# A change to a kernel

A Trainium2 kernel in raw Bass. Each change is traced through the code before it is run; then its result is given, and at the end why.

## The inputs

From the reference program:

~~~python
kernel_name = 'mk_gnn_resnorm_d1_gnn_r8_220b8f'
_drawn_inputs = setup_inputs
def setup_inputs(seed: int=0):
    np.random.seed(seed)
    _w = jnp.asarray
    def _rec_inputs():
        import jax
        import jax.numpy as jnp
        _gk = jax.random.key(seed)
        x = -0.0005121 + 1.001 * jax.random.normal(jax.random.fold_in(_gk, 1), (6250, 64), jnp.float32)
        _s = jax.random.randint(jax.random.fold_in(_gk, 2), (100000,), 0, 6250, jnp.int32)
        _d = jax.random.randint(jax.random.fold_in(_gk, 3), (100000,), 0, 6250, jnp.int32)
        _loop = jnp.arange(6250, dtype=jnp.int32)
        src = jnp.concatenate([_s, _d, _loop])
        dst = jnp.concatenate([_d, _s, _loop])
        _o = jnp.argsort(dst, stable=True)
        src = src[_o]
        dst = dst[_o]
        edge_attr_64 = -8.16379e-05 + 0.999858 * jax.random.normal(jax.random.fold_in(_gk, 11), (206250, 64), jnp.float32)
        return (x, src, dst, edge_attr_64)
    x, src, dst, edge_attr_64 = _rec_inputs()
    def _L0_gnn_setup():
        import jax, jax.numpy as jnp
        import numpy as np
        N = 6250
        EG = 200000
        IN = 64
        OUT = 64
        H = 4
        D = OUT // H
        key = jax.random.key(seed)
        ks = jax.random.split(key, 12)
        s = 1.0 / np.sqrt(IN)
        return {'x': jax.random.normal(ks[0], (N, IN), jnp.float32), 'edge_attr': jax.random.normal(ks[1], (EG, IN), jnp.float32), 'edge_index': jax.random.randint(ks[2], (2, EG), 0, N, jnp.int32), 'Wq': jax.random.uniform(ks[3], (OUT, IN), jnp.float32, -s, s), 'bq': jax.random.uniform(ks[4], (OUT,), jnp.float32, -s, s), 'Wk': jax.random.uniform(ks[5], (OUT, IN), jnp.float32, -s, s), 'bk': jax.random.uniform(ks[6], (OUT,), jnp.float32, -s, s), 'We': jax.random.uniform(ks[7], (OUT, IN), jnp.float32, -s, s), 'be': jax.random.uniform(ks[8], (OUT,), jnp.float32, -s, s), 'Wv': jax.random.uniform(ks[9], (OUT, IN), jnp.float32, -s, s), 'bv': jax.random.uniform(ks[10], (OUT,), jnp.float32, -s, s)}
    _L0_gnn_all = _L0_gnn_setup()
    _L0_gnn_in = {k: v for k, v in _L0_gnn_all.items() if k in ('Wq', 'bq', 'Wk', 'bk', 'We', 'be', 'Wv', 'bv')}
    del _L0_gnn_all
    return {'x': x, 'src': src, 'dst': dst, 'edge_attr_64': edge_attr_64, 'L0_gnn_Wq': _L0_gnn_in['Wq'], 'L0_gnn_bq': _L0_gnn_in['bq'], 'L0_gnn_Wk': _L0_gnn_in['Wk'], 'L0_gnn_bk': _L0_gnn_in['bk'], 'L0_gnn_We': _L0_gnn_in['We'], 'L0_gnn_be': _L0_gnn_in['be'], 'L0_gnn_Wv': _L0_gnn_in['Wv'], 'L0_gnn_bv': _L0_gnn_in['bv']}
def setup_inputs(seed=0):
    import zlib
    import numpy as np
    out = dict(_drawn_inputs(seed))
    spreads = {}
    factors = {'L0_gnn_bq': 2.919}
    for name, (base, spread) in spreads.items():
        noise = np.random.default_rng([zlib.crc32(name.encode()), seed]).standard_normal(out[name].shape)
        drawn = base * np.exp(spread * noise) if base else spread * noise
        out[name] = jnp.asarray(drawn.astype(out[name].dtype))
    for name, factor in factors.items():
        out[name] = (out[name] * factor).astype(out[name].dtype)
    return out
~~~

## The kernel

This version passes the check below. Lines that stand in the diff are not repeated here, as marked.

~~~python
from contextlib import ExitStack
import concourse.bass as bass
from concourse import mybir
F32 = mybir.dt.float32
BF16 = mybir.dt.bfloat16
I32 = mybir.dt.int32
ALU = mybir.AluOpType
ACT = mybir.ActivationFunctionType
AX_X = mybir.AxisListType.X
ds = bass.ds
P = 128
N = 6250
E = 206250
F = 64
H = 4
D = F // H
CLIP = 5.0
EPS = 1e-5
W = 64
T = 8
PAIRS = T // 2
TILES = -(-E // P)
# ... lines 23 to 28 stand in the diff
PASSES = -(-NPAD // W)
BASE_MAX = NPAD - W
CH = 7
CHUNKS = NT // CH
# ... lines 33 to 39 stand in the diff
            return ctx.enter_context(nc.sbuf_tensor(name, shape, dt))
        def ps(name, shape, dt):
            return ctx.enter_context(nc.psum_tensor(name, shape, dt))
        def sem(name):
            return ctx.enter_context(nc.semaphore(name))
        kv_table = nc.dram_tensor("kv_table", [NPAD, 2 * F], F32, kind="Internal").ap()
        q_table = nc.dram_tensor("q_table", [NPAD, 3 * F], BF16, kind="Internal").ap()
        xT_sb = sb("xT_sb", [F + 1, NPAD], F32)
        w_sb = sb("w_sb", [F + 1, 3 * F], F32)
# ... lines 49 to 55 stand in the diff
        dst_rel = sb("dst_rel", [P, G, T], F32)
        first_i = sb("first_i", [P, G], I32)
        base_f = sb("base_f", [P, G], F32)
        base_i = sb("base_i", [P, G], I32)
        limits = sb("limits", [P, 2], F32)
        limits_all = sb("limits_all", [P, 2], F32)
        flags = sb("flags", [P, 4], F32)
        passes_i = sb("passes_i", [P, 1], I32)
# ... lines 64 to 69 stand in the diff
        idx = sb("idx", [P, SLOTS, T], I32)
        kv = sb("kv", [P, SLOTS, T, 2 * F], F32)
        attr_sb = sb("attr_sb", [P, SLOTS, PAIRS * P], F32)
        q_win = sb("q_win", [P, SLOTS, 2, 3, F], BF16)
        onehot = sb("onehot", [P, 2, T, W], F32)
        onehot_t = sb("onehot_t", [P, PAIRS, P], BF16)
        kq = sb("kq", [P, T, F], F32)
        kqe = sb("kqe", [P, T, F], F32)
# ... lines 78 to 89 stand in the diff
        rstd = sb("rstd", [P, NT], F32)
        ee_ps = [ps(f"ee_ps{i}", [P, T, F], F32) for i in range(2)]
        qe_ps = [ps(f"qe_ps{i}", [P, T, F], F32) for i in range(2)]
        oht_ps = ps("oht_ps", [P, PAIRS, P], F32)
        sum_ps = ps("sum_ps", [P, 4, P], F32)
        iota_bank = ps("iota_bank", [P, 512], F32)
        exp_bank = ps("exp_bank", [P, 512], F32)
        iota_ps = iota_bank[:, 0:W]
        p_ps = exp_bank[:, 0:T * H]
        kv_banks = [ee_ps[0], ee_ps[1], qe_ps[0], qe_ps[1]]
        q_banks = [oht_ps, sum_ps]
        def bank(b, n):
            return b[:].rearrange("p a b -> p (a b)")[:, 0:n]
        w_loaded = sem("w_loaded")
        x_loaded = [sem(f"x_loaded{i}") for i in range(CHUNKS)]
# ... lines 105 to 111 stand in the diff
        iota_set = sem("iota_set")
        wq_scaled = sem("wq_scaled")
        kv_computed = sem("kv_computed")
        kv_staged = sem("kv_staged")
        q_computed = sem("q_computed")
        q_part0 = sem("q_part0")
        q_rested = sem("q_rested")
        q_part1 = sem("q_part1")
        q_staged = sem("q_staged")
        kv_stored = sem("kv_stored")
        q_stored = sem("q_stored")
# ... lines 123 to 136 stand in the diff
        q_loaded = [sem(f"q_loaded{j}") for j in range(SLOTS)]
        kv_gathered = [sem(f"kv_gathered{j}") for j in range(SLOTS)]
        slot_ready = sem("slot_ready")
        gathers_begun = sem("gathers_begun")
        onehot_made = sem("onehot_made")
        ee_made = sem("ee_made")
        onehot_turned = sem("onehot_turned")
        onehot_t_made = sem("onehot_t_made")
        qe_made = sem("qe_made")
        kq_made = sem("kq_made")
        kqe_made = sem("kqe_made")
        score_summed = sem("score_summed")
        score_clipped = sem("score_clipped")
        exp_made = sem("exp_made")
        msg_made = sem("msg_made")
        sums_made = sem("sums_made")
        acc_added = sem("acc_added")
# ... lines 154 to 159 stand in the diff
                sp.dma_start(w_sb[:, :], w_kvq).then_inc(w_loaded, 16)
# ... lines 161 to 189 stand in the diff
                pool.memset(we_sb[:, :], 0.0).then_inc(consts_zeroed, 1)
                pool.memset(be_sb[:, :, :], 0.0).then_inc(consts_zeroed, 1)
                pool.memset(q_win[:, :, :, :, :], 0.0).then_inc(consts_zeroed, 1)
                pool.memset(ones[:, :], 1.0).then_inc(consts_zeroed, 1)
                pool.memset(ident[:, :], 0.0).then_inc(ident_zeroed, 1)
                pool.wait_ge(ident_zeroed, 1)
# ... lines 196 to 205 stand in the diff
                for c in range(CHUNKS):
                    pe.wait_ge(x_loaded[c], 16)
                    if c >= 2:
                        pe.wait_ge(kv_staged, 2 * (c - 1))
                    for k in range(CH):
                        t = c * CH + k
                        b = kv_banks[2 * (c % 2) + k // 4]
                        mm = pe.matmul(bank(b, 512)[:, (k % 4) * 2 * F:(k % 4 + 1) * 2 * F],
                                       xT_sb[:, t * P:(t + 1) * P], w_sb[:, 0:2 * F], start=True, stop=True)
                        if k == 3 or k == CH - 1:
                            mm.then_inc(kv_computed, 1)
                pe.wait_ge(wq_scaled, 1)
                for c in range(CHUNKS):
                    if c >= 2:
                        pe.wait_ge(q_rested, c - 1)
                    for k in range(CH):
                        t = c * CH + k
                        mm = pe.matmul(bank(q_banks[c % 2], 512)[:, k * F:(k + 1) * F],
                                       xT_sb[:, t * P:(t + 1) * P], w_sb[:, 2 * F:3 * F], start=True, stop=True)
# ... lines 225 to 230 stand in the diff
                        a = c * CH + 4 * half
                        act.copy(kv_stage[:, a:a + n, :],
                                 bank(kv_banks[2 * (c % 2) + half], n * 2 * F)
                                 .rearrange("p (t f) -> p t f", f=2 * F)).then_inc(kv_staged, 1)
                for c in range(CHUNKS):
                    cols = slice(c * CH, (c + 1) * CH)
                    act.wait_ge(q_computed, c + 1)
                    act.copy(q_stage[:, cols, 0, :], bank(q_banks[c % 2], CH * F)
                             .rearrange("p (t f) -> p t f", f=F)).then_inc(q_part0, 1)
                    act.wait_ge(q_rested, c + 1)
                    act.copy(q_stage[:, cols, 1, :], q_rest[:, c % 2, :, :]).then_inc(q_part1, 1)
            @block.vector
            def _(dve):
                dve.wait_ge(w_loaded, 16)
                dve.tensor_scalar(w_sb[:, 2 * F:3 * F], w_sb[:, 2 * F:3 * F], float(D) ** -0.5, None,
                                  ALU.mult).then_inc(wq_scaled, 1)
                dve.wait_ge(iota_set, 1)
# ... lines 248 to 259 stand in the diff
                dve.wait_ge(limits_joined, 1)
# ... lines 261 to 277 stand in the diff
                    dve.tensor_tensor(q_rest[:, c % 2, :, :],
                                      bank(q_banks[c % 2], CH * F).rearrange("p (t f) -> p t f", f=F),
                                      q_stage[:, cols, 0, :], ALU.subtract).then_inc(q_rested, 1)
                    dve.wait_ge(q_part1, c + 1)
# ... lines 282 to 291 stand in the diff
                        n = pairs_of(g) * P
                        sp.dma_start(attr_sb[:, slot, 0:n], attr[ds(g, 1), :, 0:n].rearrange("o p n -> (o p) n"))\
                          .then_inc(attr_loaded[slot], 16)
                        base = sp.value_load(base_i[0:1, ds(g, 1)], min_val=0, max_val=BASE_MAX)
                        rows = q_table[ds(base, W), :].rearrange("n (s f) -> n s f", s=3)
                        sp.dma_start(q_win[0:W, slot, 0, :, :], rows).then_inc(q_loaded[slot], 16)
                        sp.dma_start(q_win[W:2 * W, slot, 1, :, :], rows).then_inc(q_loaded[slot], 16)
                    def load_next(g, slot):
                        sp.wait_ge(ee_made, g - SLOTS + 1)
                        sp.wait_ge(qe_made, g - SLOTS + 1)
                        load(g, slot)
                    for j in range(SLOTS):
                        load(j, j)
                    with sp.Fori(0, ITERS - 1) as i:
                        for j in range(SLOTS):
                            load_next(i * SLOTS + (SLOTS + j), j)
                    for g in range(ITERS * SLOTS, G):
# ... lines 309 to 327 stand in the diff
                        n = pairs_of(g)
                        pe.wait_ge(attr_loaded[slot], 16 * (turn + 1))
                        ee = bank(ee_ps[slot % 2], n * P)
                        pe.matmul(ee, ones[:, :], be_sb[:, 0:2 * n, :].rearrange("p t f -> p (t f)"),
                                  start=True, stop=False)
                        for k in range(n):
                            mm = pe.matmul(ee[:, k * P:(k + 1) * P], attr_sb[:, slot, k * P:(k + 1) * P],
                                           we_sb[:, :], start=False, stop=(k == n - 1))
                        mm.then_inc(ee_made, 1)
                        pe.wait_ge(onehot_made, g + 1)
                        for k in range(n):
                            mm = pe.transpose(oht_ps[:, k, :],
                                              onehot[:, slot % 2, 2 * k:2 * k + 2, :].rearrange("p t w -> p (t w)"),
                                              ident[:, :])
                        mm.then_inc(onehot_turned, 1)
                    def fetch_q(g, slot, turn):
                        n = pairs_of(g)
                        pe.wait_ge(q_loaded[slot], 32 * (turn + 1))
                        pe.wait_ge(onehot_t_made, g + 1)
                        for k in range(n):
                            for s in range(3):
                                mm = pe.matmul(bank(qe_ps[slot % 2], n * P)[:, k * P:(k + 1) * P],
                                               onehot_t[:, k, :], q_win[:, slot, :, s, :],
                                               start=(s == 0), stop=(s == 2))
                        mm.then_inc(qe_made, 1)
                    def sum_messages(g, slot):
                        n = pairs_of(g)
                        pe.wait_ge(msg_made, g + 1)
                        for k in range(n):
                            mm = pe.matmul(sum_ps[:, slot % 2, :],
                                           msg[:, slot % 2, 2 * k:2 * k + 2, :].rearrange("p t f -> p (t f)"),
                                           onehot[:, slot % 2, 2 * k:2 * k + 2, :].rearrange("p t w -> p (t w)"),
                                           start=(k == 0), stop=(k == n - 1))
                        mm.then_inc(sums_made, 1)
                    def step(g, slot, ahead, ahead_slot, ahead_turn):
                        if ahead is not None:
                            edges_and_onehot(ahead, ahead_slot, ahead_turn)
                        sum_messages(g, slot)
                        if ahead is not None:
                            fetch_q(ahead, ahead_slot, ahead_turn)
                    edges_and_onehot(0, 0, 0)
                    fetch_q(0, 0, 0)
                    with pe.Fori(0, ITERS) as i:
                        for j in range(SLOTS):
                            step(i * SLOTS + j, j, i * SLOTS + (j + 1), (j + 1) % SLOTS, i + (j + 1) // SLOTS)
                    for g in range(ITERS * SLOTS, G):
                        a = g + 1 if g + 1 < G else None
                        step(g, g % SLOTS, a, (g + 1) % SLOTS, (g + 1) // SLOTS)
                @block.scalar
                def _(act):
                    def keep_onehot(g):
                        n = pairs_of(g)
                        act.wait_ge(onehot_turned, g + 1)
                        act.copy(onehot_t[:, 0:n, :], oht_ps[:, 0:n, :]).then_inc(onehot_t_made, 1)
                    def step(g, ahead):
                        n = 2 * pairs_of(g) * H
                        act.wait_ge(score_clipped, g + 1)
                        act.activation(p_ps[:, 0:n], score_c[:, 0:n], ACT.Exp).then_inc(exp_made, 1)
                        if ahead is not None:
                            keep_onehot(ahead)
                    keep_onehot(0)
                    with act.Fori(0, ITERS) as i:
                        for j in range(SLOTS):
                            step(i * SLOTS + j, i * SLOTS + (j + 1))
                    for g in range(ITERS * SLOTS, G):
# ... lines 393 to 400 stand in the diff
                                          iota_ps.unsqueeze(1).to_broadcast([P, n, W]),
                                          dst_rel[:, ds(g, 1), 0:n].rearrange("p o t -> p (o t)")
                                          .unsqueeze(2).to_broadcast([P, n, W]),
                                          ALU.is_equal).then_inc(onehot_made, 1)
                    def step(g, slot, turn, ahead, next_indices):
                        n = 2 * pairs_of(g)
                        dve.wait_ge(kv_gathered[slot], 16 * T * (turn + 1) if n == T else 16 * (T * turn + n))
                        dve.wait_ge(qe_made, g + 1)
                        dve.tensor_tensor(kq[:, 0:n, :], kv[:, slot, 0:n, 0:F], qe_ps[slot % 2][:, 0:n, :],
                                          ALU.mult).then_inc(kq_made, 1)
                        dve.wait_ge(kq_made, g + 1)
                        dve.wait_ge(ee_made, g + 1)
                        dve.tensor_tensor(kqe[:, 0:n, :], kq[:, 0:n, :], ee_ps[slot % 2][:, 0:n, :],
                                          ALU.mult).then_inc(kqe_made, 1)
                        dve.wait_ge(kqe_made, g + 1)
                        dve.tensor_reduce(score[:, 0:n * H],
                                          kqe[:, 0:n, :].rearrange("p t (h d) -> p (t h) d", d=D),
                                          AX_X, ALU.add).then_inc(score_summed, 1)
                        dve.wait_ge(score_summed, g + 1)
                        dve.tensor_scalar(score_c[:, 0:n * H], score[:, 0:n * H], -CLIP, CLIP,
                                          ALU.max, ALU.min).then_inc(score_clipped, 1)
                        if ahead is not None:
                            make_onehot(ahead, (slot + 1) % SLOTS)
                        dve.wait_ge(exp_made, g + 1)
                        dve.tensor_tensor(msg[:, slot % 2, 0:n, :].rearrange("p t (h d) -> p t h d", d=D),
                                          kv[:, slot, 0:n, F:2 * F].rearrange("p t (h d) -> p t h d", d=D),
                                          p_ps[:, 0:n * H].rearrange("p (t h) -> p t h", h=H)
                                          .unsqueeze(3).to_broadcast([P, n, H, D]),
# ... lines 429 to 435 stand in the diff
                        dve.tensor_tensor(acc[0:F, nodes], acc[0:F, nodes], sum_ps[0:F, slot % 2, 0:W], ALU.add)
# ... lines 437 to 444 stand in the diff
                            step(i * SLOTS + j, j, i, i * SLOTS + (j + 1), i * SLOTS + (SLOTS + j))
                    for g in range(ITERS * SLOTS, G):
# ... lines 447 to 508 stand in the diff
                    cols = slice(c * CH, (c + 1) * CH)
                    sp.wait_ge(y_done, c + 1)
                    sp.dma_start(out[:, cols, :], y_sb[:, cols, :]).then_inc(y_stored, 16)
                sp.wait_ge(y_stored, 16 * CHUNKS)
def kernel(x, src, dst, edge_attr_64, L0_gnn_Wq, L0_gnn_bq, L0_gnn_Wk, L0_gnn_bk, L0_gnn_We, L0_gnn_be,
           L0_gnn_Wv, L0_gnn_bv):
    import numpy as np
    import concourse.bacc as bacc
    from concourse.bass_utils import run_bass_kernel_spmd
# ... lines 518 to 527 stand in the diff
        padded = np.full(groups * T * P, fill, a.dtype)
        padded[:E] = a
        return np.ascontiguousarray(padded.reshape(groups * T, P).T)
    src_tab = by_tile(src, 0, GPAD)
    dst_tab = by_tile(dst, N, G).reshape(P, G, T)
    dst_first = np.ascontiguousarray(np.broadcast_to(dst[::T * P][None, :], (P, G)))
    attr = np.zeros((G * T * P, F), edge_attr.dtype)
# ... lines 535 to 541 stand in the diff
    nc = bacc.Bacc("TRN2", target_bir_lowering=False, num_devices=1)
    args = [nc.dram_tensor(name, a.shape, mybir.dt.from_np(a.dtype), kind="ExternalInput").ap()
            for name, a in arrays.items()]
    out = nc.dram_tensor("out", (P, NT, F), F32, kind="ExternalOutput").ap()
    gnn_kernel(nc, *args, out)
    r = run_bass_kernel_spmd(nc, [arrays], core_ids=[0])
    return r.results[0]["out"].reshape(NPAD, F)[:N]
~~~

## The check

Each version is built for the chip and then run in the instruction-level simulator with its race detector on. The run must end, and the outputs must be finite and agree with the reference within bounds. A version can fail by a data race, a semaphore race, a deadlock, NaN or inf, wrong values, a read of memory that it has not written, or a refusal by the build. The simulator fills memory that was never written with NaN and refuses most reads of bytes that still belong to an earlier tile. The race detector takes semaphore waits and drains, with what follows from them, as order. Queue order serves between TensorE's matmuls and transposes, except in the row-tile case below; on another engine it does not order a compute instruction's write after an earlier compute instruction's read, whatever the distance. It also counts as data races, when nothing orders them, two engines on one PSUM bank and 32-partition quadrant, reads included; two matmuls from different row tiles of one tiling mode into one bank and quadrant; and two Pool instructions in which different Q7 cores both read or both write the same 16 partitions, the cores being counted from each operand's start partition. A wait on an engine's compute instruction covers its earlier compute instructions. Most reads of SBUF or PSUM bytes last written under another tensor's name are refused, padding included.

## Change 1, to the kernel above

~~~diff
--- before.py
+++ after.py
@@ -23,6 +23,7 @@
 G = -(-TILES // T)
 LAST_PAIRS = (TILES - (G - 1) * T + 1) // 2
 SLOTS = 4
+EARLY = 3
 ITERS = (G - 1) // SLOTS
 NT = -(-N // P)
 NPAD = NT * P
@@ -33,7 +34,7 @@
 GPAD = (ITERS + 2) * SLOTS
 assert CHUNKS * CH == NT and PASSES * W == NPAD and N < NPAD
 assert ITERS * SLOTS < G <= GPAD and TILES % 2 == 0
-def gnn_kernel(nc, xT, x_nodes, w_kvq, We_t, be_row, src_tab, dst_tab, dst_first, attr, out):
+def gnn_kernel(nc, xT, x_by_node, w_kvq, We_t, be_row, src_tab, dst_tab, dst_first, attr, out):
     ctx = ExitStack()
     with ctx:
         def sb(name, shape, dt):
@@ -49,7 +50,6 @@
         kv_stage = sb("kv_stage", [P, NT, 2 * F], F32)
         q_stage = sb("q_stage", [P, NT, 3, F], BF16)
         q_rest = sb("q_rest", [P, 2, CH, F], F32)
-        x_sb = sb("x_sb", [P, NT, F], F32)
         acc = sb("acc", [P, NPAD], F32)
         src_sb = sb("src_sb", [P, GPAD * T], I32)
         dst_i = sb("dst_i", [P, G, T], I32)
@@ -64,6 +64,7 @@
         iota_i = sb("iota_i", [P, W], I32)
         ident = sb("ident", [P, P], F32)
         fold = sb("fold", [P, F], F32)
+        fold_c = sb("fold_c", [P, F], F32)
         ones = sb("ones", [P, P], F32)
         be_sb = sb("be_sb", [P, T, F], F32)
         we_sb = sb("we_sb", [P, 2 * F], F32)
@@ -78,12 +79,8 @@
         score = sb("score", [P, T * H], F32)
         score_c = sb("score_c", [P, T * H], F32)
         msg = sb("msg", [P, 2, T, F], F32)
-        h_sb = kv_stage[:, :, 0:F]
-        c_sb = kv_stage[:, :, F:2 * F]
         sq_sb = sb("sq_sb", [P, 2, CH, F], F32)
         y_sb = sb("y_sb", [P, NT, F], F32)
-        mean = sb("mean", [P, NT], F32)
-        neg_mean = sb("neg_mean", [P, NT], F32)
         var = sb("var", [P, NT], F32)
         var_e = sb("var_e", [P, NT], F32)
         std = sb("std", [P, NT], F32)
@@ -105,7 +102,9 @@
         dst_loaded = sem("dst_loaded")
         src_loaded = sem("src_loaded")
         we_loaded = sem("we_loaded")
-        xn_loaded = sem("xn_loaded")
+        acc_loaded = sem("acc_loaded")
+        acc_zeroed = sem("acc_zeroed")
+        idx_set = sem("idx_set")
         consts_zeroed = sem("consts_zeroed")
         ident_zeroed = sem("ident_zeroed")
         ident_set = sem("ident_set")
@@ -123,14 +122,12 @@
         dst_step = sem("dst_step")
         limits_set = sem("limits_set")
         limits_joined = sem("limits_joined")
-        wv_turned = sem("wv_turned")
-        h_added = sem("h_added")
-        mean_step = sem("mean_step")
-        centered = sem("centered")
+        h_centered = sem("h_centered")
         squared = sem("squared")
         var_summed = sem("var_summed")
-        std_step = sem("std_step")
+        eps_added = sem("eps_added")
         std_rooted = sem("std_rooted")
+        rstd_made = sem("rstd_made")
         y_done = sem("y_done")
         y_stored = sem("y_stored")
         attr_loaded = [sem(f"attr_loaded{j}") for j in range(SLOTS)]
@@ -154,6 +151,16 @@
         window_moved = sem("window_moved")
         pass_sems = range(attr_loaded[0].num, window_moved.num + 1)
         assert len(pass_sems) == 3 * SLOTS + 16
+        def pairs_of(g):
+            return LAST_PAIRS if isinstance(g, int) and g == G - 1 else PAIRS
+        def gather(pool, g, slot):
+            for t in range(2 * pairs_of(g)):
+                pool.indirect_dma_start(
+                    out=kv[:, slot, t, :], out_offset=None, in_=kv_table,
+                    in_offset=bass.IndirectOffsetOnAxis(ap=idx[:, slot, t:t + 1], axis=0))\
+                    .then_inc(kv_gathered[slot], 16)
+        def copy_indices(dve, g, slot):
+            return dve.tensor_copy(idx[:, slot, :], src_sb[:, ds(g * T, T)])
         with nc.Block() as block:
             @block.sync
             def _(sp):
@@ -161,29 +168,20 @@
                 for c in range(CHUNKS):
                     cols = slice(c * CH * P, (c + 1) * CH * P)
                     sp.dma_start(xT_sb[:, cols], xT[:, cols]).then_inc(x_loaded[c], 16)
-                sp.dma_start(dst_i[:, :, :], dst_tab).then_inc(dst_loaded, 16)
-                sp.dma_start(first_i[:, :], dst_first).then_inc(dst_loaded, 16)
-                sp.dma_start(src_sb[:, :], src_tab).then_inc(src_loaded, 16)
-                sp.wait_ge(consts_zeroed, 4)
-                sp.dma_start(we_sb[0:F, 0:F], We_t).then_inc(we_loaded, 16)
-                sp.dma_start(we_sb[F:2 * F, F:2 * F], We_t).then_inc(we_loaded, 16)
-                for t in range(T):
-                    sp.dma_start(be_sb[0:1, t, :], be_row).then_inc(we_loaded, 16)
-                sp.dma_start(x_sb[:, :, :], x_nodes).then_inc(xn_loaded, 16)
                 kv_rows = kv_table.rearrange("(p t) f -> p t f", t=NT)
                 q_rows = q_table.rearrange("(p t) (s f) -> p t s f", t=NT, s=3)
                 for c in range(CHUNKS):
                     sp.wait_ge(kv_staged, 2 * (c + 1))
                     sp.dma_start(kv_rows[:, c * CH:(c + 1) * CH, :],
                                  kv_stage[:, c * CH:(c + 1) * CH, :]).then_inc(kv_stored, 16)
+                sp.wait_ge(acc_zeroed, 1)
+                sp.dma_start(acc[0:F, :], x_by_node).then_inc(acc_loaded, 16)
                 for c in range(CHUNKS):
                     sp.wait_ge(q_staged, c + 1)
                     sp.dma_start(q_rows[:, c * CH:(c + 1) * CH, :, :],
                                  q_stage[:, c * CH:(c + 1) * CH, :, :]).then_inc(q_stored, 16)
-                sp.wait_ge(src_loaded, 16)
-                sp.wait_ge(we_loaded, 16 * (2 + T))
-                sp.wait_ge(xn_loaded, 16)
-                sp.wait_ge(kv_stored, 16 * CHUNKS)
+                sp.wait_ge(we_loaded, 16 * 3)
+                sp.wait_ge(acc_loaded, 16)
                 sp.wait_ge(q_stored, 16 * CHUNKS)
             @block.gpsimd
             def _(pool):
@@ -196,10 +194,14 @@
                 pool.affine_select(out=ident[:, :], in_=ident[:, :], compare_op=ALU.not_equal, fill=1.0,
                                    base=0, pattern=[[-1, P]], channel_multiplier=1).then_inc(ident_set, 1)
                 pool.iota(iota_i[:, :], pattern=[[1, W]], base=0, channel_multiplier=0).then_inc(iota_set, 1)
-                pool.memset(acc[:, :], 0.0).then_inc(consts_zeroed, 1)
+                pool.memset(acc[:, :], 0.0).then_inc(acc_zeroed, 1)
                 pool.wait_ge(limits_set, 2)
                 pool.partition_all_reduce(limits_all[:, :], limits[:, :], P,
                                           bass.bass_isa.ReduceOp.max).then_inc(limits_joined, 1)
+                pool.wait_ge(idx_set, SLOTS)
+                pool.wait_ge(kv_stored, 16 * CHUNKS)
+                for g in range(EARLY):
+                    gather(pool, g, g)
             @block.tensor
             def _(pe):
                 pe.wait_ge(w_loaded, 16)
@@ -225,6 +227,13 @@
                     mm.then_inc(q_computed, 1)
             @block.scalar
             def _(act):
+                act.dma_start(dst_i[:, :, :], dst_tab).then_inc(dst_loaded, 16)
+                act.dma_start(first_i[:, :], dst_first).then_inc(dst_loaded, 16)
+                act.dma_start(src_sb[:, :], src_tab).then_inc(src_loaded, 16)
+                act.wait_ge(consts_zeroed, 4)
+                act.dma_start(we_sb[0:F, 0:F], We_t).then_inc(we_loaded, 16)
+                act.dma_start(we_sb[F:2 * F, F:2 * F], We_t).then_inc(we_loaded, 16)
+                act.dma_start(be_sb[0:1, :, :], be_row.unsqueeze(1).to_broadcast([1, T, F])).then_inc(we_loaded, 16)
                 for c in range(CHUNKS):
                     for half, n in ((0, 4), (1, CH - 4)):
                         act.wait_ge(kv_computed, 2 * c + half + 1)
@@ -248,12 +257,17 @@
                 dve.tensor_copy(iota_ps, iota_i[:, :]).then_inc(dst_step, 1)
                 dve.wait_ge(ident_set, 1)
                 dve.tensor_tensor(fold[:, :], ident[:, 0:F], ident[:, F:2 * F], ALU.add).then_inc(dst_step, 1)
+                dve.wait_ge(dst_step, 2)
+                dve.tensor_scalar(fold_c[:, :], fold[:, :], -1.0 / F, None, ALU.add).then_inc(dst_step, 1)
+                dve.wait_ge(src_loaded, 16)
+                for j in range(SLOTS):
+                    copy_indices(dve, j, j).then_inc(idx_set, 1)
                 dve.wait_ge(dst_loaded, 32)
                 dve.tensor_scalar(base_f[:, :], first_i[:, :], float(BASE_MAX), None, ALU.min).then_inc(dst_step, 1)
-                dve.wait_ge(dst_step, 3)
+                dve.wait_ge(dst_step, 4)
                 base_b = base_f[:, :].unsqueeze(2).to_broadcast([P, G, T])
                 dve.tensor_tensor(dst_rel[:, :, :], dst_i[:, :, :], base_b, ALU.subtract).then_inc(dst_step, 1)
-                dve.wait_ge(dst_step, 4)
+                dve.wait_ge(dst_step, 5)
                 rel = dst_rel[:, :, :].rearrange("p g t -> p (g t)")
                 dve.tensor_reduce(limits[:, 0:1], rel, AX_X, ALU.max).then_inc(limits_set, 1)
                 dve.tensor_reduce(limits[:, 1:2], rel, AX_X, ALU.min, negate=True).then_inc(limits_set, 1)
@@ -261,17 +275,17 @@
                 dve.tensor_scalar(flags[:, 0:1], limits_all[:, 0:1], float(W - 1), None, ALU.is_gt)\
                    .then_inc(dst_step, 1)
                 dve.tensor_scalar(flags[:, 1:2], limits_all[:, 1:2], 0.0, None, ALU.is_gt).then_inc(dst_step, 1)
-                dve.wait_ge(dst_step, 6)
+                dve.wait_ge(dst_step, 7)
                 dve.tensor_tensor(flags[:, 2:3], flags[:, 0:1], flags[:, 1:2], ALU.max).then_inc(dst_step, 1)
-                dve.wait_ge(dst_step, 7)
+                dve.wait_ge(dst_step, 8)
                 dve.tensor_scalar(flags[:, 3:4], flags[:, 2:3], -1.0, 1.0, ALU.mult, ALU.add).then_inc(dst_step, 1)
                 dve.tensor_scalar(passes_i[:, :], flags[:, 2:3], float(PASSES - 1), 1.0, ALU.mult, ALU.add)\
                    .then_inc(dst_step, 1)
-                dve.wait_ge(dst_step, 9)
+                dve.wait_ge(dst_step, 10)
                 dve.tensor_scalar(base_i[:, :], base_f[:, :], flags[:, 3:4], None, ALU.mult).then_inc(dst_step, 1)
                 dve.scalar_tensor_tensor(out=dst_rel[:, :, :], in0=base_b, scalar=flags[:, 2:3],
                                          in1=dst_rel[:, :, :], op0=ALU.mult, op1=ALU.add).then_inc(dst_step, 1)
-                dve.wait_ge(dst_step, 11)
+                dve.wait_ge(dst_step, 12)
                 for c in range(CHUNKS):
                     cols = slice(c * CH, (c + 1) * CH)
                     dve.wait_ge(q_part0, c + 1)
@@ -282,10 +296,8 @@
                     dve.tensor_tensor(q_stage[:, cols, 2, :], q_rest[:, c % 2, :, :],
                                       q_stage[:, cols, 1, :], ALU.subtract).then_inc(q_staged, 1)
         passes = nc.values_load(passes_i[0:1, 0:1], min_val=1, max_val=PASSES)
-        with nc.Fori(0, passes):
+        with nc.Fori(0, passes) as this_pass:
             with nc.Block() as block:
-                def pairs_of(g):
-                    return LAST_PAIRS if isinstance(g, int) and g == G - 1 else PAIRS
                 @block.sync
                 def _(sp):
                     def load(g, slot):
@@ -309,19 +321,20 @@
                         load_next(g, g % SLOTS)
                 @block.gpsimd
                 def _(pool):
-                    def gather(g, slot):
-                        pool.wait_ge(slot_ready, g + 1)
+                    def gather_next(g, slot):
+                        pool.wait_ge(slot_ready, g - SLOTS + 1)
                         pool.sem_inc(gathers_begun, 1)
-                        for t in range(2 * pairs_of(g)):
-                            pool.indirect_dma_start(
-                                out=kv[:, slot, t, :], out_offset=None, in_=kv_table,
-                                in_offset=bass.IndirectOffsetOnAxis(ap=idx[:, slot, t:t + 1], axis=0))\
-                                .then_inc(kv_gathered[slot], 16)
-                    with pool.Fori(0, ITERS) as i:
+                        gather(pool, g, slot)
+                    with pool.If(this_pass > 0):
+                        for g in range(EARLY):
+                            gather(pool, g, g)
+                    for g in range(EARLY, SLOTS):
+                        gather(pool, g, g)
+                    with pool.Fori(0, ITERS - 1) as i:
                         for j in range(SLOTS):
-                            gather(i * SLOTS + j, j)
+                            gather_next(i * SLOTS + (SLOTS + j), j)
                     for g in range(ITERS * SLOTS, G):
-                        gather(g, g % SLOTS)
+                        gather_next(g, g % SLOTS)
                 @block.tensor
                 def _(pe):
                     def edges_and_onehot(g, slot, turn):
@@ -393,8 +406,6 @@
                         step(g, g + 1 if g + 1 < G else None)
                 @block.vector
                 def _(dve):
-                    def copy_indices(g, slot):
-                        dve.tensor_copy(idx[:, slot, :], src_sb[:, ds(g * T, T)]).then_inc(slot_ready, 1)
                     def make_onehot(g, slot):
                         n = 2 * pairs_of(g)
                         dve.tensor_tensor(onehot[:, slot % 2, 0:n, :],
@@ -429,7 +440,7 @@
                                           ALU.mult).then_inc(msg_made, 1)
                         if next_indices is not None:
                             dve.wait_ge(msg_made, g + 1)
-                            copy_indices(next_indices, slot)
+                            copy_indices(dve, next_indices, slot).then_inc(slot_ready, 1)
                         base = dve.value_load(base_i[0:1, ds(g, 1)], min_val=0, max_val=BASE_MAX)
                         nodes = ds(base, W)
                         dve.wait_ge(sums_made, g + 1)
@@ -437,8 +448,6 @@
                         dve.tensor_tensor(acc[F:2 * F, nodes], acc[F:2 * F, nodes],
                                           sum_ps[F:2 * F, slot % 2, W:2 * W], ALU.add).then_inc(acc_added, 1)
                         dve.wait_ge(acc_added, g + 1)
-                    for j in range(SLOTS):
-                        copy_indices(j, j)
                     make_onehot(0, 0)
                     with dve.Fori(0, ITERS) as i:
                         for j in range(SLOTS):
@@ -447,62 +456,55 @@
                         step(g, g % SLOTS, g // SLOTS, g + 1 if g + 1 < G else None, None)
                     dve.tensor_scalar(iota_ps, iota_ps, float(W), None, ALU.add).then_inc(window_moved, 1)
                     dve.tensor_scalar(base_i[:, :], base_i[:, :], float(W), None, ALU.add).then_inc(window_moved, 1)
-                    dve.wait_ge(window_moved, 2)
+                    for j in range(SLOTS):
+                        copy_indices(dve, j, j).then_inc(window_moved, 1)
+                    dve.wait_ge(window_moved, 2 + SLOTS)
             nc.all_engine_barrier(sems_to_clear=pass_sems)
         with nc.Block() as block:
-            last_banks = [ee_ps[0], ee_ps[1], qe_ps[0], qe_ps[1]]
+            h_banks = [bank(b, CH * F).rearrange("p (t f) -> p t f", f=F) for b in (
+                ee_ps[0], ee_ps[1], qe_ps[0], qe_ps[1], oht_ps, sum_ps, exp_bank)]
+            assert len(h_banks) == CHUNKS
             @block.tensor
             def _(pe):
                 for c in range(CHUNKS):
-                    if c >= len(last_banks):
-                        pe.wait_ge(h_added, c - len(last_banks) + 1)
                     for k in range(CH):
-                        mm = pe.matmul(bank(last_banks[c % 4], 512)[:, k * F:(k + 1) * F],
-                                       acc[:, c * CH + k:NPAD:NT], fold[:, :], start=True, stop=True)
-                    mm.then_inc(wv_turned, 1)
+                        mm = pe.matmul(h_banks[c][:, k, :], acc[:, c * CH + k:NPAD:NT], fold_c[:, :],
+                                       start=True, stop=True)
+                    mm.then_inc(h_centered, 1)
+            @block.scalar
+            def _(act):
+                def square(c):
+                    act.wait_ge(h_centered, c + 1)
+                    if c >= 2:
+                        act.wait_ge(var_summed, c - 1)
+                    act.activation(sq_sb[:, c % 2, :, :], h_banks[c], ACT.Square).then_inc(squared, 1)
+                square(0)
+                for c in range(CHUNKS):
+                    if c + 1 < CHUNKS:
+                        square(c + 1)
+                    act.wait_ge(eps_added, c + 1)
+                    act.activation(std[:, c * CH:(c + 1) * CH], var_e[:, c * CH:(c + 1) * CH], ACT.Sqrt)\
+                       .then_inc(std_rooted, 1)
             @block.vector
             def _(dve):
-                for c in range(CHUNKS):
+                def variance(c):
                     cols = slice(c * CH, (c + 1) * CH)
-                    dve.wait_ge(wv_turned, c + 1)
-                    dve.tensor_tensor(h_sb[:, cols, :], bank(last_banks[c % 4], CH * F)
-                                      .rearrange("p (t f) -> p t f", f=F), x_sb[:, cols, :],
-                                      ALU.add).then_inc(h_added, 1)
-                    dve.wait_ge(h_added, c + 1)
-                    dve.tensor_reduce(mean[:, cols], h_sb[:, cols, :], AX_X, ALU.add).then_inc(mean_step, 1)
-                    dve.wait_ge(mean_step, 2 * c + 1)
-                    dve.tensor_scalar(neg_mean[:, cols], mean[:, cols], -1.0 / F, None, ALU.mult).then_inc(mean_step, 1)
-                    dve.wait_ge(mean_step, 2 * c + 2)
-                    dve.tensor_tensor(c_sb[:, cols, :], h_sb[:, cols, :],
-                                      neg_mean[:, cols].unsqueeze(2).to_broadcast([P, CH, F]),
-                                      ALU.add).then_inc(centered, 1)
-                    if c >= 1:
-                        dve.wait_ge(squared, c)
-                        dve.tensor_reduce(var[:, (c - 1) * CH:c * CH], sq_sb[:, (c - 1) % 2, :, :], AX_X, ALU.add)\
-                           .then_inc(var_summed, 1)
-                dve.wait_ge(squared, CHUNKS)
-                dve.tensor_reduce(var[:, (CHUNKS - 1) * CH:NT], sq_sb[:, (CHUNKS - 1) % 2, :, :], AX_X, ALU.add)\
-                   .then_inc(var_summed, 1)
-                dve.wait_ge(var_summed, CHUNKS)
-                dve.tensor_scalar(var_e[:, :], var[:, :], 1.0 / F, EPS, ALU.mult, ALU.add).then_inc(std_step, 1)
-                dve.wait_ge(std_rooted, 1)
-                dve.reciprocal(rstd[:, :], std[:, :]).then_inc(std_step, 1)
-                dve.wait_ge(std_step, 2)
+                    dve.wait_ge(squared, c + 1)
+                    dve.tensor_reduce(var[:, cols], sq_sb[:, c % 2, :, :], AX_X, ALU.add).then_inc(var_summed, 1)
+                    dve.wait_ge(var_summed, c + 1)
+                    dve.tensor_scalar(var_e[:, cols], var[:, cols], 1.0 / F, EPS, ALU.mult, ALU.add)\
+                       .then_inc(eps_added, 1)
+                variance(0)
                 for c in range(CHUNKS):
                     cols = slice(c * CH, (c + 1) * CH)
-                    dve.tensor_tensor(y_sb[:, cols, :], c_sb[:, cols, :],
+                    if c + 1 < CHUNKS:
+                        variance(c + 1)
+                    dve.wait_ge(std_rooted, c + 1)
+                    dve.reciprocal(rstd[:, cols], std[:, cols]).then_inc(rstd_made, 1)
+                    dve.wait_ge(rstd_made, c + 1)
+                    dve.tensor_tensor(y_sb[:, cols, :], h_banks[c],
                                       rstd[:, cols].unsqueeze(2).to_broadcast([P, CH, F]),
                                       ALU.mult).then_inc(y_done, 1)
-            @block.scalar
-            def _(act):
-                for c in range(CHUNKS):
-                    cols = slice(c * CH, (c + 1) * CH)
-                    act.wait_ge(centered, c + 1)
-                    if c >= 2:
-                        act.wait_ge(var_summed, c - 1)
-                    act.activation(sq_sb[:, c % 2, :, :], c_sb[:, cols, :], ACT.Square).then_inc(squared, 1)
-                act.wait_ge(std_step, 1)
-                act.activation(std[:, :], var_e[:, :], ACT.Sqrt).then_inc(std_rooted, 1)
             @block.sync
             def _(sp):
                 for c in range(CHUNKS):
@@ -518,10 +520,10 @@
     x, src, dst, edge_attr = (np.asarray(a) for a in (x, src, dst, edge_attr_64))
     Wq, bq, Wk, bk, We, be, Wv, bv = (np.asarray(a) for a in (
         L0_gnn_Wq, L0_gnn_bq, L0_gnn_Wk, L0_gnn_bk, L0_gnn_We, L0_gnn_be, L0_gnn_Wv, L0_gnn_bv))
-    x_nodes = np.zeros((NPAD, F), x.dtype)
-    x_nodes[:N] = x
-    x_nodes = x_nodes.reshape(P, NT, F)
-    xT = np.ascontiguousarray(x_nodes.transpose(2, 1, 0)).reshape(F, NPAD)
+    x_padded = np.zeros((NPAD, F), x.dtype)
+    x_padded[:N] = x
+    x_by_node = np.ascontiguousarray(x_padded.T)
+    xT = np.ascontiguousarray(x_padded.reshape(P, NT, F).transpose(2, 1, 0)).reshape(F, NPAD)
     xT = np.concatenate([xT, np.ones((1, NPAD), x.dtype)], 0)
     w_kvq = np.concatenate([np.concatenate([Wk.T, Wv.T, Wq.T], 1), np.concatenate([bk, bv, bq])[None]], 0)
     def by_tile(a, fill, groups):
@@ -535,7 +537,7 @@
     attr[:E] = edge_attr
     attr = np.ascontiguousarray(attr.reshape(G, PAIRS, 2, P, F).transpose(0, 2, 4, 1, 3)).reshape(G, 2 * F, PAIRS * P)
     arrays = {
-        "xT": xT, "x_nodes": x_nodes, "w_kvq": np.ascontiguousarray(w_kvq), "We_t": np.ascontiguousarray(We.T),
+        "xT": xT, "x_by_node": x_by_node, "w_kvq": np.ascontiguousarray(w_kvq), "We_t": np.ascontiguousarray(We.T),
         "be_row": np.ascontiguousarray(be[None, :]), "src_tab": src_tab, "dst_tab": dst_tab,
         "dst_first": dst_first, "attr": attr,
     }
~~~

### Trace

1. Hunks in order.
 - `EARLY = 3`; argument `x_by_node` replaces `x_nodes`.
 - `x_sb`, `mean`, `neg_mean`, `h_sb` and `c_sb` go; `fold_c` [128, 64] F32 arrives.
 - Semaphores `acc_loaded`, `acc_zeroed`, `idx_set`, `h_centered`, `eps_added` and `rstd_made` arrive.
 - `pairs_of`, `gather` and `copy_indices` move outward.
 - The dst, src, We and be loads move from sync to scalar. The eight be loads become one broadcast load.
 - sync loads `acc[0:F, :]` from `x_by_node`.
 - pool issues gathers for slots 0..2 in the first block.
 - vector makes `fold_c`, copies four index slots and renumbers its `dst_step` waits.
 - The pass loop gets `this_pass`, `pool.If` and `gather_next`; `slot_ready` no longer counts the first four copies.
 - The last block puts seven chunks in seven PSUM banks through `h_banks`. ACT squares, and DVE takes variance, reciprocal and product.
 - The host builds `x_by_node`.

2. Constants. TILES = 1612, G = 202, LAST_PAIRS = 2, ITERS = 50, NT = 49, NPAD = 6272, CHUNKS = 7, GPAD = 208. SBUF drops 49*64*4 = 12544 B for `x_sb` and 392 B for the means, and gains 256 B. Space is no concern.

3. Is the scalar queue's start safe? It issues three loads, then `act.wait_ge(consts_zeroed, 4)`. Pool makes exactly four such increments: `we_sb`, `be_sb`, `q_win`, `ones`. The DMAs into `we_sb` and `be_sb` therefore follow their memsets. `we_loaded` gets three increments of 16, and sync waits for `16 * 3`. The source `be_row.unsqueeze(1).to_broadcast([1, T, F])` is [1, 8, 64], as is `be_sb[0:1, :, :]`; the Trainium skill allows a DMA source to repeat. Closed.

4. `acc`: pool's memset increments `acc_zeroed`, sync waits for 1, loads rows 0..63, and later waits `acc_loaded` 16 before the block ends. `x_by_node` is [64, 6272] with the column equal to the node, which is how `acc[0:F, nodes]` is indexed. Rows 64..127 stay zero until messages arrive. Closed.

5. `dst_step`: iota copy 1, fold 2, wait 2, `fold_c` 3, `base_f` 4, wait 4, `dst_rel` 5, wait 5, two flags 6 and 7, wait 7, flag 2 makes 8, wait 8, then 9 and 10, wait 10, then 11 and 12, wait 12. Every wait equals the count issued so far. Closed.

6. Early gathers. Do they read a complete table and written indices? Pool waits `idx_set` 4, met by four DVE copies made after `src_loaded` 16, and `kv_stored` 112 = 7 stores * 16, the full total. Both inputs are complete. Each of `kv_gathered[0..2]` rises by 8*16 = 128. Slot 3 is gathered in the pass, after the same `idx_set` wait. DVE's first waits are for 128 on each slot. The semaphores are cleared only after a pass, by `all_engine_barrier`. Closed.

7. `slot_ready` trips. DVE step g increments it to g+1 after copying indices for g+4.
 - g = 4: `gather_next` waits for 1, met by step 0, which has waited `msg_made` 1 and therefore no longer needs kv slot 0.
 - g = 100: waits for 97, met by step 96, same slot 0.
 - g = 199 (i = 48, j = 3): waits for 196.
 - g = 200 and 201: wait for 197 and 198; 200 increments are made in all.
 The idx rewrite comes after `kv_gathered[slot]` was awaited, so the gather has finished reading. Indices for 202 and 203 fit in `src_sb`, which has 208*8 columns, and are never gathered. Only one turn of a slot is in flight at a time. `gathers_begun` has no waiter before or after. Closed.

8. Between passes DVE copies slots 0..3 and waits `window_moved` 2+4. All gathers were awaited by the steps, down to g = 201 in slot 1 with 4 tiles. In pass 0 the `If` is skipped, since slots 0..2 are already gathered; in later passes all four slots are gathered. `pass_sems` still holds 12+16 semaphores. The counts agree. Whether `this_pass > 0` is accepted by `pool.If` rests on the builder and is not shown wrong by any line.

9. Final algebra. `fold[p, f]` is 1 where p mod 64 = f. `fold_c` subtracts 1/64 everywhere, so the matmul yields h_f − (1/64)·sum h, with x already in `acc`. This is the centred value, and 63/64 and 1/64 are exact. The variance is sum/64 + EPS. The values are right.

10. Final synchronization. ACT: square(0), square(1), wait `eps_added` 1, sqrt 0, then square(2), which needs `var_summed` 1, given by DVE's `variance(0)`. DVE: variance(0), variance(1) needing `squared` 2, then `std_rooted` 1, reciprocal, product. Middle trip c = 3: square(4) needs `var_summed` 3, already made by variance(2). Last trip c = 6: no further square; `eps_added` 7, `std_rooted` 7. No cycle. `sq_sb` parity is guarded by `var_summed`. For PSUM, DVE's product reads bank c after `std_rooted` c+1, by which time ACT's squares up to c+1 are complete. square(c+2) uses another bank, and each matmul group has its own bank. No collision.

11. Operand shapes of `h_banks`. The helper is
 `def bank(b, n): return b[:].rearrange("p a b -> p (a b)")[:, 0:n]`,
 whose left side names three dimensions. The seven arguments are:
 - `ee_ps[0]`, `ee_ps[1]`, `qe_ps[0]`, `qe_ps[1]`: [P, T, F], three dimensions.
 - `oht_ps`: [P, PAIRS, P], three.
 - `sum_ps`: [P, 4, P], three.
 - `exp_bank`: `ps("exp_bank", [P, 512], F32)`, two dimensions.
 Is `exp_bank` perhaps reshaped or redeclared in the diff? No hunk touches its declaration or `bank`. Did an earlier call pass it to `bank`? No: the old users are `kv_banks`, `q_banks`, `last_banks`, `ee_ps` and `qe_ps`, all three-dimensional, while `exp_bank` was only sliced directly as `exp_bank[:, 0:T * H]`. The seventh element thus applies a three-name pattern to a [128, 512] access pattern. The names p, a, b cannot be matched to two dimensions, and no size for a or b is given.

12. When is this met? The list comprehension runs in plain Python while the kernel is being constructed, at the opening of the last block, before any instruction is simulated. It does not depend on data or schedule. The assertion `len(h_banks) == CHUNKS` would hold with 7 but is never reached.

13. Weighing. Synchronization, counts and arithmetic all close in steps 3 to 10. The one fault is the rank mismatch in `bank(exp_bank, CH * F)`, and it precedes all execution. The forecast is that construction of the kernel stops with a refused rearrange. What remains open is that the builder's rearrange might tolerate a missing dimension, which is unlikely.

Verdict before the run: the build refuses it (chance of passing: 6 in 100).

### Result

The version was refused by the build.

~~~text
ValueError: Input dims and shape must have the same length. input_dims = [["p"], ["a"], ["b"]], input_shape = [128, 512]
  line 548, in kernel: gnn_kernel(nc, *args, out)
  line 464, in gnn_kernel: h_banks = [bank(b, CH * F).rearrange("p (t f) -> p t f", f=F) for b in (
  line 99, in bank: return b[:].rearrange("p a b -> p (a b)")[:, 0:n]
~~~

## Trying a fix

Step 11 found this fault. The message's `input_dims` p, a, b are the three names in `bank`; its `input_shape` [128, 512] is `exp_bank`, the seventh member of `h_banks`. The repair tried here gives chunk 6 the first 448 columns of `exp_bank` without that three-name pattern.

~~~diff
--- before.py
+++ after.py
@@ -462,6 +462,7 @@
             nc.all_engine_barrier(sems_to_clear=pass_sems)
         with nc.Block() as block:
-            h_banks = [bank(b, CH * F).rearrange("p (t f) -> p t f", f=F) for b in (
-                ee_ps[0], ee_ps[1], qe_ps[0], qe_ps[1], oht_ps, sum_ps, exp_bank)]
+            h_flat = [bank(b, CH * F) for b in (ee_ps[0], ee_ps[1], qe_ps[0], qe_ps[1], oht_ps, sum_ps)]
+            h_flat.append(exp_bank[:, 0:CH * F])
+            h_banks = [b.rearrange("p (t f) -> p t f", f=F) for b in h_flat]
             assert len(h_banks) == CHUNKS
             @block.tensor
~~~

Slicing `exp_bank` directly gives [128, 448], which the two-name pattern splits into [128, 7, 64] like the other six. The list still has seven members on seven separate banks, and no count or allocation changes. Construction had already passed `pool.If` and the pass loop before stopping. The risk left is a race or wrong value that the refusal hid in the early gathers or the last block, though steps 6 to 10 close them. Chance of passing: 87 in 100.

The patched version passed the check.

The run confirms that the patched version builds, ends and agrees with the reference; it was not run on a chip. The patch cures the fault: chunk 6 keeps its own bank and its `[P, CH, F]` view, no wait is added, and no overlap or part of the change is given up. Declaring `exp_bank` with three dimensions and flattening it where `p_ps` slices it is another place to mend.

## Why change 1 failed

A rearrange pattern must name as many input dimensions as the access pattern has, even where the total size would fit; the rule comes from the build's message. Before the change the helper stood unchanged, but every tensor handed to it in the printed lines had three dimensions, while `exp_bank` was only sliced directly, for `p_ps`.

On a chip. The build refuses this version, so no program exists and nothing reaches a chip.

The trace in hindsight. The forecast was right, by the real cause. Steps 11 and 12 decided it, and the message's call chain confirms both. Step 13's doubt, that rearrange might tolerate a missing dimension, is settled by the message. Step 8 left open whether `pool.If` accepts `this_pass > 0`; the patched version keeps that line, so it builds. The trace named no second fault, and the run of the patched version showed none. Step 11's statement about old users of `bank` covers the printed lines, those in the diff included.

To carry over. When a change passes a further tensor to an existing reshaping helper, compare that tensor's number of dimensions with the number of terms on the left side of the helper's pattern, a group in parentheses counting as one term, even if its total size already fits.
